# A change to a kernel

A Trainium2 kernel in raw Bass. Each change is traced through the code before it is run; then its result is given, and at the end why.

## The inputs

From the reference program:

~~~python
kernel_name = 'mk_flamingo_gated_d1_seqx_r4_073d47'
~~~

The reference program's inputs, by name, type and shape:

~~~text
x: float32 [32, 128, 256]
ctx_1024: float32 [32, 128, 256]
g_xattn: float32 [1]
g_ffn: float32 [1]
L0_xattn_igate_w: float32 [8, 768]
L0_xattn_igate_b: float32 [8]
L0_xattn_fgate_w: float32 [8, 768]
L0_xattn_fgate_b: float32 [8]
L0_xattn_ln_scale: float32 [256]
L0_ffn_wg: float32 [256, 8]
L0_ffn_w1: float32 [8, 256, 1024]
L0_ffn_b1: float32 [8, 1024]
L0_ffn_w2: float32 [8, 1024, 256]
L0_ffn_b2: float32 [8, 256]
~~~

## The kernel

This version passes the check below. Parts that the changes do not touch are left out, as marked.

~~~python
from contextlib import ExitStack
import concourse.bass as bass
from concourse import mybir
F32 = mybir.dt.float32
F32R = mybir.dt.float32r
BF16 = mybir.dt.bfloat16
I32 = mybir.dt.int32
U32 = mybir.dt.uint32
ALU = mybir.AluOpType
ACT = mybir.ActivationFunctionType
AX_X = mybir.AxisListType.X
P = 128
LN_EPS = 1e-5
NORM_EPS = 1e-6
GATE_EPS = 1e-9
MASKED = -1.0e30
LOWEST = -3.0e38
def flamingo_block(nc, x, ctx_in, g_xattn, g_ffn, igate_w, igate_b, fgate_w, fgate_b, ln_scale,
                   wg, w1, b1, w2, b2, out):
    B, S, D = x.shape
    HEADS = igate_w.shape[0]
    DH = D // HEADS
    DC = D // P
    E, _, HID = w1.shape
    HC = HID // P
    TOP = 2
    N = B * S
    CAP = -(-TOP * N // E)
    assert S == P and HEADS * DH == D and CAP % P == 0 and B % 16 == 0
    GB = 4
    GROUPS = B // GB
    GW = GB * S
    PAIR_TILES = B * HEADS // P
    BT = B // PAIR_TILES
    PARTS = 3
    KA = PARTS * HEADS
    VW = DH + 1
# ... lines 38 to 43 stand in the diff
    UW = UT * P
# ... lines 45 to 51 stand in the diff
    out_rows = out.rearrange("b s d -> (b s) d")
    with ExitStack() as keep:
        def sb(name, shape, dt=F32, stack=keep):
            return stack.enter_context(nc.sbuf_tensor(name, shape, dt))
        def sem(name):
            return keep.enter_context(nc.semaphore(name))
        ident = sb("ident", [P, P])
        ident_bf = sb("ident_bf", [P, P], BF16)
        ones_bf = sb("ones_bf", [P, P], BF16)
        tri_bf = sb("tri_bf", [P, P], BF16)
        w_raw1 = sb("w_raw1", [P, DC, HID])
        w_raw2 = sb("w_raw2", [P, HC, D])
        b1_rows = sb("b1_rows", [E * HC, P])
        b1_cols = sb("b1_cols", [P, E * HC])
        b2_all = sb("b2_all", [P, E, D])
# ... lines 67 to 76 stand in the diff
        q_rows = sb("q_rows", [P, 2, GB, D], stack=cell)
        g_stats = sb("g_stats", [P, GB, 6], stack=cell)
# ... lines 79 to 81 left out
        gate_rows = sb("gate_rows", [2 * HEADS, 3 * D], stack=cell)
# ... lines 83 to 87 left out
        PW = PAIR_TILES * S
# ... lines 89 to 133 left out
        c_in = sb("c_in", [P, 2, GB, D], stack=gates_only)
        gates_only.close()
        x_c = sb("x_c", [P, 4, D], stack=cell)
        c_c = sb("c_c", [P, 4, D], stack=cell)
        x1 = sb("x1", [P, 4, D], stack=cell)
        xn = sb("xn", [P, 4, D], stack=cell)
        cell.close()
        route = ExitStack()
        def rt(name, shape, dt=F32):
            return sb(name, shape, dt, stack=route)
        rmax = rt("rmax", [P, B])
        rz = rt("rz", [P, B, E])
# ... lines 146 to 197 stand in the diff
        xl = sb("xl", [P, 2, DC, UW], F32R)
        hf = sb("hf", [P, 3, UW])
        hh = sb("hh", [P, 2, HC, UW], F32R)
        hl = sb("hl", [P, 2, HC, UW], F32R)
        y_b = sb("y_b", [P, 2, UT, D])
        y_w = sb("y_w", [P, 2, UT, D])
        ps = keep.enter_context(nc.psum_tensor("ps", [P, 8, 512], F32))
# ... lines 205 to 257 left out
        lg_ps = sem("lg_ps")
        lg_done = sem("lg_done")
# ... lines 260 to 265 stand in the diff
        rt_c = sem("rt_c")
        count_ps = sem("count_ps")
        cv_id = sem("cv_id")
        cv_w = sem("cv_w")
        rh_done = sem("rh_done")
        slot_ps = sem("slot_ps")
        slots_done = sem("slots_done")
# ... lines 273 to 277 left out
        xg_ld = [sem("xg_ld0"), sem("xg_ld1")]
# ... lines 279 to 287 left out
        yw_done = sem("yw_done")
# ... lines 289 to 304 left out
        def _(sp):
# ... lines 306 to 345 left out
            def load_qk(i, r):
                pair, t = 2 * i + r, r % 2
# ... lines 348 to 351 left out
                for j in range(NJ):
                    sp.dma_start(q_bd[j * DH:(j + 1) * DH, t, :, j],
                                 qT[j * DH:(j + 1) * DH, :, two].rearrange("p c (b s) -> p c b s", s=S)).then_inc(pe_ld[t], 16)
            def load_z(i, r):
                pair, t = 2 * i + r, r % 2
                slots = slice(2 * t, 2 * t + 2)
                sp.dma_start(z_lhs[PARTS:PARTS + KA, slots],
                             a_dram[bass.ds(2 * pair, 2)].rearrange("b h j s -> (h j) b s")).then_inc(pe_ld[t], 16)
                sp.dma_start(z_rhs[0:PARTS, slots],
                             m_dram[:, bass.ds(2 * pair, 2)].rearrange("j b h s -> j b (h s)")).then_inc(pe_ld[t], 16)
            def pair_rows(rows, pair):
                return rows[bass.ds(2 * pair * S, 2 * S)].rearrange("(b p) d -> p b d", p=P)
            def load_c(i, r):
                pair, t = 2 * i + r, r % 2
                if later(pair, 2):
                    sp.wait_ge(v_ready, 2 * pair - 2)
                sp.dma_start(c_c[:, 2 * t:2 * t + 2], pair_rows(ctx_rows, pair)).then_inc(cc_ld[t], 16)
            def load_x(i, r):
                pair, t = 2 * i + r, r % 2
                if later(pair, 2):
                    sp.wait_ge(x1_done, 2 * pair - 2)
                sp.dma_start(x_c[:, 2 * t:2 * t + 2], pair_rows(x_rows, pair)).then_inc(xc_ld[t], 16)
            def store_rows(i, r):
                pair, t = 2 * i + r, r % 2
# ... lines 376 to 382 stand in the diff
            sp.wait_ge(dump_st, 16)
            load_c(0, 0)
# ... lines 385 to 394 left out
            def pair_step(i, r):
                for stage, lag in ((load_qk, 0), (load_z, 0), (load_c, 0), (load_x, 1), (store_rows, 3)):
                    if live(2 * i + r - lag, B // 2):
                        stage(i, r - lag)
            pair_step(0, 2)
            sp.dma_start(b2_all[:], b2.rearrange("(a e) d -> a e d", a=1).broadcast_to([P, E, D])).then_inc(w_ld, 16)
# ... lines 401 to 406 left out
            pair_step(0, B // 2)
            sp.dma_start(w_raw1[:], w1[0].rearrange("(c p) h -> p c h", p=P)).then_inc(w_ld, 16)
# ... lines 409 to 414 stand in the diff
                sp.dma_start(w_raw1[:], w1[bass.ds(e, 1)].rearrange("e (c p) h -> p (e c) h", p=P)).then_inc(w_ld, 16)
                sp.wait_ge(w2h_done, e)
                sp.wait_ge(w2l_done, e)
                sp.dma_start(w_raw2[:], w2[bass.ds(e, 1)].rearrange("e (k p) d -> p (e k) d", p=P)).then_inc(w_ld, 16)
            sp.wait_ge(y_st, 16 * E * SLOT_TILES)
            for q in range(4):
                rows = slice(q * N // 4, (q + 1) * N // 4)
# ... lines 422 to 424 left out
        def _(pool):
            nc.gpsimd.memset(ident[:], 0.0).then_inc(rt_c, 1)
            nc.gpsimd.memset(tri_bf[:], 1.0).then_inc(rt_c, 1)
            pool.wait_ge(rt_c, 2)
            nc.gpsimd.affine_select(out=ident[:], in_=ident[:], compare_op=ALU.not_equal, fill=1.0, base=0,
                                    pattern=[[-1, P]], channel_multiplier=1).then_inc(const_ready, 1)
# ... lines 431 to 449 left out
            nc.gpsimd.affine_select(out=tri_bf[:], in_=tri_bf[:], compare_op=ALU.is_ge, fill=0.0, base=0,
                                    pattern=[[1, P]], channel_multiplier=-1).then_inc(const_ready, 1)
            pool.wait_ge(rt_c, 5)
            nc.gpsimd.affine_select(out=mask_bf[:], in_=mask_bf[:], compare_op=ALU.is_ge, fill=MASKED, base=0,
                                    pattern=[[0, 4], [1, S]], channel_multiplier=-1).then_inc(const_ready, 1)
            nc.gpsimd.memset(z_lhs[0:PARTS], 1.0).then_inc(const_ready, 1)
            for g in range(2, 4):
                group_rstd(g, g % 2)
                for j in range(PARTS):
                    if (j < 2) == (g == 2):
                        pool.wait_ge(rt_c, 5 + j)
                        nc.gpsimd.affine_select(out=z_rhs[:, 0].rearrange("p (h s) -> p h s", h=HEADS),
                                                in_=z_rhs[:, 0].rearrange("p (h s) -> p h s", h=HEADS),
                                                compare_op=ALU.not_equal, fill=1.0, base=-(PARTS + j),
                                                pattern=[[-PARTS, HEADS], [0, S]], channel_multiplier=1).then_inc(rt_c, 1)
# ... lines 465 to 470 stand in the diff
            def values(i, r):
                b, k = 4 * i + r, r % 2
# ... lines 473 to 478 left out
            def head_rstd(i, r):
# ... lines 480 to 486 left out
                nc.gpsimd.tensor_scalar(h_var[:], h_mv[:, k, 1:2], LN_EPS, None, ALU.add).then_inc(h_pool, 1)
                pool.wait_ge(h_pool, b + 1)
                nc.gpsimd.tensor_tensor(h_rstd[:, k], h_var[:], neg_half[:, 0:1], ALU.pow).then_inc(h_rs, 1)
            def row_rstd(i, r):
# ... lines 491 to 497 left out
                nc.gpsimd.tensor_scalar(x_var[:], x_mv[:, k, 1:2], LN_EPS, None, ALU.add).then_inc(x_pool, 1)
                pool.wait_ge(x_pool, b + 1)
                nc.gpsimd.tensor_tensor(x_rstd[:, k], x_var[:], neg_half[:, 0:1], ALU.pow).then_inc(x_rs, 1)
            def pool_step(i, r):
                for stage, lag in ((row_rstd, 3), (head_rstd, 2), (values, 0)):
                    if live(4 * i + r - lag, B):
                        stage(i, r - lag)
# ... lines 505 to 511 left out
            pool.wait_ge(xn_done, B)
            pool.wait_ge(lg_done, B)
# ... lines 514 to 543 stand in the diff
                pool.wait_ge(ix_done, u + 1)
                pool.sem_inc(waited, 1)
                for j in range(UT):
                    nc.gpsimd.indirect_dma_start(xg[:, k, j], None, xn_dram,
                                                 bass.IndirectOffsetOnAxis(ap=g_ix[:, k, j:j + 1], axis=0)).then_inc(xg_ld[k], 16)
            def scatter(u, k):
                if not isinstance(u, int) or u >= 1:
                    pool.wait_ge(y_st, 16 * UT * u)
                pool.sem_inc(waited, 1)
                nc.gpsimd.tensor_copy(s_ix[:, k], scatter_idx[:, bass.ds(u * UT, UT)]).then_inc(six_done, 1)
                pool.wait_ge(six_done, u + 1)
                for j in range(UT):
                    pool.wait_ge(yw_done, UT * u + j + 1)
                    pool.sem_inc(waited, 1)
                    nc.gpsimd.indirect_dma_start(acc_dram, bass.IndirectOffsetOnAxis(ap=s_ix[:, k, j:j + 1], axis=0),
                                                 y_w[:, k, j], None, compute_op=ALU.add).then_inc(y_st, 16)
# ... lines 560 to 571 left out
        def _(act):
# ... lines 573 to 616 left out
            def copy_xnT(i, r):
# ... lines 618 to 621 left out
                nc.scalar.copy(xnT[:], ps[:, 6, 0:DC * S].rearrange("p (c s) -> p c s", s=S)).then_inc(xnT_done, 1)
            def copy_logits(i, r):
                b = 4 * i + r
                act.wait_ge(lg_ps, b + 1)
                nc.scalar.copy(logits[:, bass.ds(b, 1)].rearrange("p a e -> p (a e)"), ps[:, 7, 0:E]).then_inc(lg_done, 1)
            def act_step(i, r):
                for stage, lag in ((copy_xnT, 5), (decays, 0), (copy_logits, 5)):
                    if live(4 * i + r - lag, B):
                        stage(i, r - lag)
# ... lines 631 to 636 left out
            with act.Fori(2, B // 4) as i:
                for r in range(4):
# ... lines 639 to 646 stand in the diff
                    act.wait_ge(g1_ps, 2 * HC * (e - 1))
                nc.scalar.copy(w1h[:, k], w_raw1[:]).then_inc(w1h_done, 1)
# ... lines 649 to 654 stand in the diff
                    if not isinstance(u, int) or u >= 2:
                        act.wait_ge(g1_ps, HC * (u - 1))
                    nc.scalar.copy(xh[:, k, c], ps[:, c, :]).then_inc(xh_done, 1)
            def gelu(u, par):
                for m in range(HC):
                    act.wait_ge(g1_ps, HC * u + m + 1)
                    slot = (HC * par + m) % 3
                    if not isinstance(u, int) or HC * u + m >= 3:
                        act.wait_ge(hl_done, HC * u + m - 2)
                    b1_c = HC * (u // 2) + m if isinstance(u, int) else None
                    bias = b1_cols[:, b1_c:b1_c + 1] if b1_c is not None else b1_cols[:, bass.ds(b1_at[0] + m, 1)]
                    nc.scalar.activation(hf[:, slot], ps[:, 2 + (HC * par + m) % 3, :], ACT.Gelu, bias=bias).then_inc(gelu_done, 1)
            def weigh_y(u, k):
                for j in range(UT):
                    if j % 2 == 0:
# ... lines 670 to 684 stand in the diff
                if s >= 2:
                    weigh_y(s - 2, s % 2)
        @block.tensor
        def _(pe):
# ... lines 689 to 696 left out
            def turn_ctx(g, k):
                pe.wait_ge(c_ld[k], 16 * ((g - k) // 2) + 16 if isinstance(g, int) else 8 * (g - k) + 16)
                for c in range(DC):
                    if not isinstance(g, int) or g >= 1:
                        pe.wait_ge(kT_done, DC * (g - 1) + c + 1)
                    for b in range(GB):
                        last = nc.tensor.transpose(ps[:, c, b * S:(b + 1) * S], c_in[:, k, b, c * P:(c + 1) * P], ident[:])
                    last.then_inc(kT_ps, 1)
            def turn_q(g, k):
# ... lines 706 to 708 left out
                for c in range(DC):
                    for b in range(GB):
                        last = nc.tensor.transpose(ps[:, 2 + c, b * S:(b + 1) * S], q_rows[:, k, b, c * P:(c + 1) * P], ident[:])
# ... lines 712 to 756 left out
            def head_sums(i, r):
# ... lines 758 to 762 left out
                for h in range(HEADS):
                    last = nc.tensor.matmul(ps[:, 4 + h // 4, (h % 4) * P:(h % 4) * P + VWIN], cT[:, k, h * S:(h + 1) * S],
                                            v_ext[:, k, h * VW:h * VW + VWIN], start=True, stop=True)
                last.then_inc(h_ps, 1)
            def turn_xn(i, r):
# ... lines 768 to 771 left out
                for c in range(DC):
                    last = nc.tensor.transpose(ps[:, 6, c * S:(c + 1) * S], xn[:, r % 4, c * P:(c + 1) * P], ident[:])
                last.then_inc(xnT_ps, 1)
            def router(i, r):
# ... lines 776 to 779 left out
                for c in range(DC):
                    last = nc.tensor.matmul(ps[:, 7, 0:LPAD], xnT[:, c], wg_pad[:, c].rearrange("p r e -> p (r e)"),
                                            start=(c == 0), stop=(c == DC - 1))
                last.then_inc(lg_ps, 1)
            def pe_step(i, r):
                for stage, lag in ((turn_xn, 5), (exponents, 0), (scores, 0), (router, 5), (head_sums, 1)):
                    if live(4 * i + r - lag, B):
                        stage(i, r - lag)
# ... lines 788 to 796 left out
            with pe.Fori(2, B // 4) as i:
                for r in range(4):
# ... lines 799 to 814 stand in the diff
                pe.wait_ge(xg_ld[k], 16 * UT * (u // 2 + 1) if isinstance(u, int) else 8 * UT * (u - k) + 16 * UT)
                for c in range(DC):
                    if not isinstance(u, int) or u >= 1:
                        pe.wait_ge(xl_done, DC * (u - 1) + c + 1)
                    for j in range(UT):
                        last = nc.tensor.transpose(ps[:, c, j * P:(j + 1) * P], xg[:, k, j, c * P:(c + 1) * P], ident[:])
                    last.then_inc(xT_ps, 1)
            def hidden(u, k, wk, par):
# ... lines 823 to 825 left out
                for m in range(HC):
# ... lines 827 to 830 left out
                    for c in range(DC):
                        nc.tensor.matmul(ps[:, bank, :], w1h[:, wk, c, ms], xh[:, k, c], start=(c == 0), stop=False)
                        nc.tensor.matmul(ps[:, bank, :], w1h[:, wk, c, ms], xl[:, k, c], start=False, stop=False)
                        last = nc.tensor.matmul(ps[:, bank, :], w1l[:, wk, c, ms], xh[:, k, c], start=False, stop=(c == DC - 1))
                    last.then_inc(g1_ps, 1)
            def outputs(u, k, wk):
# ... lines 837 to 839 left out
                for j in range(UT):
                    if j % 2 == 0 and (not isinstance(u, int) or u >= 1):
                        pe.wait_ge(yb_done, 2 * (u - 1) + j // 2 + 1)
                    js = slice(j * P, (j + 1) * P)
                    o = ps[:, 5 + j // 2, (j % 2) * D:(j % 2 + 1) * D]
                    for m in range(HC):
                        nc.tensor.matmul(o, hh[:, k, m, js], w2h[:, wk, m], start=(m == 0), stop=False)
                        nc.tensor.matmul(o, hh[:, k, m, js], w2l[:, wk, m], start=False, stop=False)
# ... lines 848 to 854 stand in the diff
                if 1 <= s <= UNITS:
                    hidden(s - 1, (s - 1) % 2, ((s - 1) // 2) % 2, (s - 1) % 3)
# ... lines 857 to 859 left out
        def _(dve):
            nc.vector.memset(q_bd[:], 0.0).then_inc(const_v, 1)
            dve.wait_ge(wT_copied, 2)
            nc.vector.tensor_tensor(gate_wk[:], gate_wT[:, DC:2 * DC], gate_wT[:, 2 * DC:3 * DC], ALU.add).then_inc(wk_ready, 1)
            def stats(g, k):
                dve.wait_ge(x_ld[k], 16 * ((g - k) // 2) + 16 if isinstance(g, int) else 8 * (g - k) + 16)
# ... lines 866 to 870 left out
                for b in range(GB):
                    last = nc.vector.bn_stats(g_stats[:, b], x_in[:, k, b])
                last.then_inc(g_seq, 1)
                dve.wait_ge(g_seq, g + 1)
                dve.sem_inc(waited, 1)
                for b in range(GB):
                    last = nc.vector.bn_aggr(g_mv[:, k, b], g_stats[:, b])
# ... lines 878 to 1048 left out
                    dve_step(i, r)
            for r in range(B, B + LAST_LAG):
# ... lines 1051 to 1144 stand in the diff
                nc.vector.tensor_tensor(w1l[:, k], w_raw1[:], w1h[:, k].bitcast(F32), ALU.subtract).then_inc(w1l_done, 1)
                dve.wait_ge(w2h_done, e + 1)
                nc.vector.tensor_tensor(w2l[:, k], w_raw2[:], w2h[:, k].bitcast(F32), ALU.subtract).then_inc(w2l_done, 1)
            def rest_x(u, k):
                for c in range(DC):
                    dve.wait_ge(xh_done, DC * u + c + 1)
                    nc.vector.tensor_tensor(xl[:, k, c], ps[:, c, :], xh[:, k, c].bitcast(F32), ALU.subtract).then_inc(xl_done, 1)
            def split_h(u, k, par):
                if not isinstance(u, int) or u >= 2:
                    dve.wait_ge(y_ps, 2 * (u - 1))
                for m in range(HC):
# ... lines 1156 to 1159 left out
                    nc.vector.tensor_tensor(hl[:, k, m], hf[:, slot], hh[:, k, m].bitcast(F32), ALU.subtract).then_inc(hl_done, 1)
# ... lines 1161 to 1198 left out
~~~

## The check

Each version is built for the chip and then run in the instruction-level simulator with its race detector on. The run must end, and the outputs must be finite and agree with the reference within bounds. A version can fail by a data race, a semaphore race, a deadlock, NaN or inf, wrong values, a read of memory that it has not written, or a refusal by the build. The simulator fills memory that was never written with NaN and refuses most reads of bytes that still belong to an earlier tile.

## Change 1, to the kernel above

~~~diff
--- before.py
+++ after.py
@@ -38,6 +38,7 @@
     VWIN = 3 * VW
     LPAD = 96
     SLOT_TILES = CAP // P
+    W = E * SLOT_TILES
     KT = TOP * B
     UNITS = 2 * E
     UT = SLOT_TILES // 2
@@ -45,7 +46,7 @@
     gates_dram = nc.dram_tensor("gates_scratch", [2 * HEADS, N], F32, kind="Internal").ap()
     a_dram = nc.dram_tensor("a_scratch", [B, HEADS, PARTS, S], BF16, kind="Internal").ap()
     m_dram = nc.dram_tensor("m_scratch", [PARTS, B, HEADS, S], BF16, kind="Internal").ap()
-    xn_dram = nc.dram_tensor("xn_scratch", [N, D], F32, kind="Internal").ap()
+    xn_dram = nc.dram_tensor("xn_scratch", [N, D + E], F32, kind="Internal").ap()
     acc_dram = nc.dram_tensor("acc_scratch", [N + CAP, D], F32, kind="Internal").ap()
     x_rows = x.rearrange("b s d -> (b s) d")
     ctx_rows = ctx_in.rearrange("b s d -> (b s) d")
@@ -67,10 +68,19 @@
         gx = sb("gx", [P, 2])
         tanh_g = sb("tanh_g", [P, 2])
         logits = sb("logits", [P, B, E])
-        slot_w = sb("slot_w", [P, E * SLOT_TILES])
         gather_idx = sb("gather_idx", [P, E * SLOT_TILES], U32)
         scatter_idx = sb("scatter_idx", [P, E * SLOT_TILES], U32)
         att = ExitStack()
+        rank = sb("rank", [P, B, E], stack=att)
+        reset = sb("reset", [P, E, B], stack=att)
+        iota_i = sb("iota_i", [P, P], I32, stack=att)
+        iota_bf = sb("iota_bf", [P, P], BF16, stack=att)
+        tile_i = sb("tile_i", [P, TOP, B], I32, stack=att)
+        tile1 = sb("tile1", [P, KT], BF16, stack=att)
+        part_i = sb("part_i", [P, 1], I32, stack=att)
+        part_f = sb("part_f", [P, 1], stack=att)
+        dump_i = sb("dump_i", [P, E, SLOT_TILES], I32, stack=att)
+        dump = sb("dump", [P, W], stack=att)
         qT = sb("qT", [P, DC, N], stack=att)
         kT = sb("kT", [P, DC, N], stack=att)
         cell = ExitStack()
@@ -146,52 +156,48 @@
         rexp = rt("rexp", [P, B, E])
         rsum = rt("rsum", [P, B])
         rrec = rt("rrec", [P, B])
-        score = rt("score", [P, B, E])
+        score = rt("score", [P, TOP, B, E])
         best = rt("best", [P, TOP, B])
-        req = rt("req", [P, B, E])
-        rkey = rt("rkey", [P, B, E])
+        req = rt("req", [P, TOP, B, E])
+        rkey = rt("rkey", [P, TOP, B, E])
         kmax = rt("kmax", [P, TOP, B])
-        score2 = rt("score2", [P, B, E])
-        chosen = rt("chosen", [P, B, E])
-        rank = rt("rank", [P, B, E])
-        onehot = rt("onehot", [P, E, TOP, B], BF16)
-        reset = rt("reset", [P, E, KT])
+        chosen = rt("chosen", [P, TOP, B, E])
+        onehot = rt("onehot", [P, TOP, E, B], BF16)
         gsum = rt("gsum", [P, B])
         gclip = rt("gclip", [P, B])
         grec = rt("grec", [P, B])
         gval = rt("gval", [P, TOP, B])
-        gw_t = rt("gw_t", [P, KT])
-        before = rt("before", [P, E * KT])
-        loc0 = rt("loc0", [P, E * KT])
-        loc = rt("loc", [P, E, KT])
-        locsel = rt("locsel", [P, E, KT])
-        pos = rt("pos", [P, KT])
+        gw_t = rt("gw_t", [P, TOP, B])
+        gw_e = rt("gw_e", [P, TOP, B, E])
+        gw_all = rt("gw_all", [P, B, E])
+        before = rt("before", [P, TOP, E, B])
+        apart = rt("apart", [P, TOP, E, B])
+        after = rt("after", [P, E, B])
+        loc = rt("loc", [P, TOP, E, B])
+        locsel = rt("locsel", [P, TOP, E, B])
         pos_i = rt("pos_i", [P, KT], I32)
         row_i = rt("row_i", [P, KT], I32)
         col_i = rt("col_i", [P, KT], I32)
-        row_f = rt("row_f", [P, KT])
-        col_f = rt("col_f", [P, KT])
         col_b = rt("col_b", [P, KT])
         col_s = rt("col_s", [P, KT])
-        token1 = rt("token1", [P, TOP, B])
-        token_i = rt("token_i", [P, TOP, B], I32)
-        iota_i = rt("iota_i", [P, P], I32)
-        iota_f = rt("iota_f", [P, P])
-        colhot = rt("colhot", [P, KT, E * SLOT_TILES])
-        dump_i = rt("dump_i", [P, E, SLOT_TILES], I32)
-        dump = rt("dump", [P, E * SLOT_TILES])
-        slot_t = rt("slot_t", [P, E * SLOT_TILES])
-        empty = rt("empty", [P, E * SLOT_TILES])
-        dumped = rt("dumped", [P, E * SLOT_TILES])
-        rowhot = qT[:].rearrange("p c n -> p (c n)").rearrange("p (k r) -> p k r", r=P)
-        colval = kT[:].rearrange("p c n -> p (c n)").rearrange("p (k r) -> p k r", r=P)
+        QK = KT // 4
+        iota_rep = rt("iota_rep", [P, QK, P], BF16)
+        row_rep = rt("row_rep", [P, 4, QK, P], BF16)
+        rowhot = rt("rowhot", [P, KT, P], BF16)
+        colhot = rt("colhot", [P, KT, W], BF16)
+        colval = rt("colval", [P, KT, 2, W], BF16)
+        slot_n = rt("slot_n", [P, 2, W])
+        slot_t = rt("slot_t", [P, W])
+        empty = rt("empty", [P, W])
+        dumped = rt("dumped", [P, W])
         route.close()
         att.close()
         w1h = sb("w1h", [P, 2, DC, HID], F32R)
         w1l = sb("w1l", [P, 2, DC, HID], F32R)
         w2h = sb("w2h", [P, 2, HC, D], F32R)
         w2l = sb("w2l", [P, 2, HC, D], F32R)
-        xg = sb("xg", [P, 2, UT, D])
+        xg = sb("xg", [P, 2, UT, D + E])
+        w_u = sb("w_u", [P, 4, UT])
         g_ix = sb("g_ix", [P, 2, UT], U32)
         s_ix = sb("s_ix", [P, 2, UT], U32)
         xh = sb("xh", [P, 2, DC, UW], F32R)
@@ -260,6 +266,15 @@
         x1_st = [sem("x1_st0"), sem("x1_st1")]
         xn_st = [sem("xn_st0"), sem("xn_st1")]
         dump_st = sem("dump_st")
+        top_v = sem("top_v")
+        gw_v = sem("gw_v")
+        pos_v = [sem("pos_v0"), sem("pos_v1")]
+        oh_done = sem("oh_done")
+        hot_v = sem("hot_v")
+        row_done = sem("row_done")
+        rep_done = sem("rep_done")
+        gw_st = sem("gw_st")
+        wu_done = sem("wu_done")
         rt_v = sem("rt_v")
         rt_a = sem("rt_a")
         rt_p = sem("rt_p")
@@ -376,7 +391,7 @@
                 sp.wait_ge(x1_done, 2 * pair + 2)
                 sp.dma_start(pair_rows(acc_dram, pair), x1[:, 2 * t:2 * t + 2]).then_inc(x1_st[t], 16)
                 sp.wait_ge(xn_done, 2 * pair + 2)
-                sp.dma_start(pair_rows(xn_dram, pair), xn[:, 2 * t:2 * t + 2]).then_inc(xn_st[t], 16)
+                sp.dma_start(pair_rows(xn_dram, pair)[:, :, 0:D], xn[:, 2 * t:2 * t + 2]).then_inc(xn_st[t], 16)
             load_gates(0)
             sp.wait_ge(qT_done, GROUPS)
             sp.wait_ge(kT_done, DC * GROUPS)
@@ -409,6 +424,8 @@
             pair_step(0, B // 2 + 1)
             sp.dma_start(w_raw2[:], w2[0].rearrange("(k p) d -> p k d", p=P)).then_inc(w_ld, 16)
             pair_step(0, B // 2 + 2)
+            sp.wait_ge(gw_v, 7)
+            sp.dma_start(xn_dram[:, D:D + E].rearrange("(b p) e -> p b e", p=P), gw_all[:]).then_inc(gw_st, 16)
             with sp.Fori(1, E) as e:
                 sp.wait_ge(w1h_done, e)
                 sp.wait_ge(w1l_done, e)
@@ -465,6 +482,19 @@
             with pool.Fori(2, GROUPS // 2) as i:
                 for k in range(2):
                     group_rstd(2 * i + k, k)
+            nc.gpsimd.iota(iota_i[:], pattern=[[1, P]], base=0, channel_multiplier=0).then_inc(rt_p, 1)
+            nc.gpsimd.iota(tile_i[:], pattern=[[0, TOP], [1, B]], base=1, channel_multiplier=0).then_inc(rt_p, 1)
+            nc.gpsimd.iota(part_i[:], pattern=[[0, 1]], base=0, channel_multiplier=1).then_inc(rt_p, 1)
+            nc.gpsimd.iota(dump_i[:], pattern=[[0, E], [1, SLOT_TILES]], base=N + P, channel_multiplier=SLOT_TILES).then_inc(rt_p, 1)
+            for e in range(E):
+                nc.gpsimd.memset(rank[:, :, e:e + 1], float(E - e)).then_inc(rt_p, 1)
+            nc.gpsimd.memset(reset[:], 1.0).then_inc(rt_p, 1)
+            pool.wait_ge(rt_p, 5 + E)
+            nc.gpsimd.memset(reset[:, :, 0:1], 0.0).then_inc(rt_p, 1)
+            nc.gpsimd.tensor_copy(iota_bf[:], iota_i[:]).then_inc(rt_p, 1)
+            nc.gpsimd.tensor_copy(tile1[:], tile_i[:].rearrange("p k b -> p (k b)")).then_inc(rt_p, 1)
+            nc.gpsimd.tensor_copy(part_f[:], part_i[:]).then_inc(rt_p, 1)
+            nc.gpsimd.tensor_copy(dump[:], dump_i[:].rearrange("p e j -> p (e j)")).then_inc(rt_p, 1)
             pool.wait_ge(rt_c, 8)
             for k in range(1, 4):
                 nc.gpsimd.tensor_copy(z_rhs[:, k], z_rhs[:, 0]).then_inc(const_ready, 1)
@@ -514,30 +544,21 @@
             for k in range(2):
                 pool.wait_ge(xn_st[k], 16 * (B // 4))
                 pool.wait_ge(x1_st[k], 16 * (B // 4))
-            nc.gpsimd.iota(iota_i[:], pattern=[[1, P]], base=0, channel_multiplier=0).then_inc(rt_p, 1)
-            nc.gpsimd.iota(token_i[:], pattern=[[0, TOP], [S, B]], base=1, channel_multiplier=1).then_inc(rt_p, 1)
-            nc.gpsimd.iota(dump_i[:], pattern=[[0, E], [1, SLOT_TILES]], base=N + 1, channel_multiplier=SLOT_TILES).then_inc(rt_p, 1)
-            for e in range(E):
-                nc.gpsimd.memset(rank[:, :, e:e + 1], float(E - e)).then_inc(rt_p, 1)
-            nc.gpsimd.memset(reset[:], 1.0).then_inc(rt_p, 1)
-            pool.wait_ge(rt_p, 12)
-            nc.gpsimd.memset(reset[:, :, 0:1], 0.0).then_inc(rt_p, 1)
-            nc.gpsimd.tensor_copy(iota_f[:], iota_i[:]).then_inc(rt_p, 1)
-            nc.gpsimd.tensor_copy(token1[:], token_i[:]).then_inc(rt_p, 1)
-            nc.gpsimd.tensor_copy(dump[:], dump_i[:].rearrange("p e j -> p (e j)")).then_inc(rt_p, 1)
+            nc.gpsimd.tensor_copy(iota_rep[:], iota_bf[:].unsqueeze(1).broadcast_to([P, QK, P])).then_inc(rep_done, 1)
             for q in range(4):
-                pool.wait_ge(rt_v, 33 + q)
-                ks = slice(q * KT // 4, (q + 1) * KT // 4)
-                nc.gpsimd.tensor_tensor(colval[:, ks, E * SLOT_TILES:],
-                                        colhot[:, ks, :], gw_t[:, ks].unsqueeze(2).broadcast_to([P, KT // 4, E * SLOT_TILES]),
-                                        ALU.mult).then_inc(cv_w, 1)
-            pool.wait_ge(slots_done, 3)
+                pool.wait_ge(hot_v, q + 1)
+                ks = slice(q * QK, (q + 1) * QK)
+                nc.gpsimd.tensor_tensor(colval[:, ks, 0], colhot[:, ks], tile1[:, ks].unsqueeze(2).broadcast_to([P, QK, W]),
+                                        ALU.mult).then_inc(cv_id, 1)
+            pool.wait_ge(slots_done, 2)
+            pool.wait_ge(gw_st, 16)
             for k in range(2):
                 pool.wait_ge(xn_st[k], 16 * (B // 4))
             pool.wait_ge(dump_st, 16)
             def gather(u, k):
                 if not isinstance(u, int) or u >= 2:
                     pool.wait_ge(xT_ps, 2 * (u - 1))
+                    pool.wait_ge(wu_done, u - 1)
                     pool.wait_ge(xg_ld[k], 8 * UT * (u - k))
                 pool.sem_inc(waited, 1)
                 nc.gpsimd.tensor_copy(g_ix[:, k], gather_idx[:, bass.ds(u * UT, UT)]).then_inc(ix_done, 1)
@@ -639,8 +660,14 @@
                     act_step(i, r)
             for r in range(B, B + LAST_LAG):
                 act_step(0, r)
-            act.wait_ge(rt_v, 2)
+            act.wait_ge(top_v, 2)
             nc.scalar.activation(rexp[:], rz[:], ACT.Exp).then_inc(rt_a, 1)
+            for q in range(4):
+                ks = slice(q * QK, (q + 1) * QK)
+                act.wait_ge(pos_v[q // 2], 6 + q // 2)
+                nc.scalar.copy(row_rep[:, q], row_i[:, ks].unsqueeze(2).broadcast_to([P, QK, P])).then_inc(row_done, 1)
+                act.wait_ge(hot_v, q + 1)
+                nc.scalar.mul(colval[:, ks, 1], colhot[:, ks], part_f[:, 0:1]).then_inc(cv_w, 1)
             def split_w(e, k):
                 act.wait_ge(w_ld, 32 * e + 48)
                 if not isinstance(e, int) or e >= 2:
@@ -649,6 +676,11 @@
                 if not isinstance(e, int) or e >= 2:
                     act.wait_ge(y_ps, 2 * 2 * (e - 1))
                 nc.scalar.copy(w2h[:, k], w_raw2[:]).then_inc(w2h_done, 1)
+            def keep_weights(u, k):
+                act.wait_ge(xg_ld[k], 16 * UT * (u // 2 + 1) if isinstance(u, int) else 8 * UT * (u - k) + 16 * UT)
+                if not isinstance(u, int) or u >= 4:
+                    act.wait_ge(yw_done, UT * (u - 3))
+                nc.scalar.copy(w_u[:, u % 4], xg[:, k, :, D + u // 2]).then_inc(wu_done, 1)
             def round_x(u, k):
                 for c in range(DC):
                     act.wait_ge(xT_ps, DC * u + c + 1)
@@ -670,15 +702,16 @@
                         act.wait_ge(yb_done, 2 * u + j // 2 + 1)
                     if not isinstance(u, int) or u >= 2:
                         act.wait_ge(y_st, 16 * UT * (u - 1))
-                    scale = slot_w[:, bass.ds(u * UT + j, 1)]
-                    nc.scalar.mul(y_w[:, k, j], y_b[:, k, j], scale).then_inc(yw_done, 1)
+                    nc.scalar.mul(y_w[:, k, j], y_b[:, k, j], w_u[:, u % 4, j:j + 1]).then_inc(yw_done, 1)
             b1_at = [0]
             act.wait_ge(slot_ps, 1)
-            act.wait_ge(slots_done, 3)
+            act.wait_ge(slots_done, 2)
+            act.wait_ge(gw_st, 16)
             for s in range(UNITS + 2):
                 if s < UNITS and s % 2 == 0:
                     split_w(s // 2, (s // 2) % 2)
                 if s < UNITS:
+                    keep_weights(s, s % 2)
                     round_x(s, s % 2)
                 if 1 <= s <= UNITS:
                     gelu(s - 1, (s - 1) % 3)
@@ -799,16 +832,17 @@
                     pe_step(i, r)
             for r in range(B, B + LAST_LAG):
                 pe_step(0, r)
-            pe.wait_ge(rt_v, 21)
-            oh = onehot[:].rearrange("p e k b -> p (e k b)")
-            nc.tensor.matmul(ps[:, 0, :], ones_bf[:], oh, start=True, stop=True).then_inc(count_ps, 1)
-            nc.tensor.matmul(ps[:, 1, :], tri_bf[:], oh, start=True, stop=True).then_inc(count_ps, 1)
+            for k in range(TOP):
+                pe.wait_ge(oh_done, k + 1)
+                oh = onehot[:, k].rearrange("p e b -> p (e b)")
+                nc.tensor.matmul(ps[:, 2 * k, 0:E * B], ones_bf[:], oh, start=True, stop=True)
+                nc.tensor.matmul(ps[:, 2 * k + 1, 0:E * B], tri_bf[:], oh, start=True, stop=True).then_inc(count_ps, 1)
             for q in range(4):
                 pe.wait_ge(cv_id, q + 1)
                 pe.wait_ge(cv_w, q + 1)
                 pe.wait_ge(rh_done, q + 1)
-                for kt in range(q * KT // 4, (q + 1) * KT // 4):
-                    last = nc.tensor.matmul(ps[:, 2, 0:2 * E * SLOT_TILES], rowhot[:, kt], colval[:, kt],
+                for kt in range(q * QK, (q + 1) * QK):
+                    last = nc.tensor.matmul(ps[:, 4, 0:2 * W], rowhot[:, kt], colval[:, kt].rearrange("p a w -> p (a w)"),
                                             start=(kt == 0), stop=(kt == KT - 1))
             last.then_inc(slot_ps, 1)
             def turn_x(u, k):
@@ -848,7 +882,7 @@
                         last = nc.tensor.matmul(o, hl[:, k, m, js], w2h[:, wk, m], start=False, stop=(m == HC - 1))
                     if j % 2 == 1:
                         last.then_inc(y_ps, 1)
-            pe.wait_ge(slots_done, 3)
+            pe.wait_ge(slots_done, 2)
             for s in range(UNITS + 2):
                 if s < UNITS:
                     turn_x(s, s % 2)
@@ -1051,94 +1085,159 @@
                 dve_step(0, r)
             def over(t, n=E):
                 return t.unsqueeze(2).broadcast_to([P, B, n])
-            dve.wait_ge(rt_p, 12 + 4)
+            dve.wait_ge(rt_p, E + 10)
             dve.wait_ge(lg_done, B)
             for k in range(2):
                 dve.wait_ge(xn_st[k], 16 * (B // 4))
-            nc.vector.tensor_reduce(rmax[:], logits[:], AX_X, ALU.max).then_inc(rt_v, 1)
+                dve.wait_ge(x1_st[k], 16 * (B // 4))
+            nc.vector.tensor_reduce(rmax[:], logits[:], AX_X, ALU.max).then_inc(top_v, 1)
+            dve.wait_ge(top_v, 1)
+            nc.vector.tensor_tensor(rz[:], logits[:], over(rmax[:]), ALU.subtract).then_inc(top_v, 1)
+            dve.wait_ge(rt_a, 1)
+            nc.vector.tensor_reduce(rsum[:], rexp[:], AX_X, ALU.add).then_inc(top_v, 1)
+            dve.wait_ge(top_v, 3)
+            nc.vector.reciprocal(rrec[:], rsum[:]).then_inc(top_v, 1)
+            dve.wait_ge(top_v, 4)
+            nc.vector.tensor_tensor(score[:, 0], rexp[:], over(rrec[:]), ALU.mult).then_inc(top_v, 1)
+            def top_best(k):
+                dve.wait_ge(top_v, 5 + 6 * k)
+                nc.vector.tensor_reduce(best[:, k], score[:, k], AX_X, ALU.max).then_inc(top_v, 1)
+            def top_equal(k):
+                dve.wait_ge(top_v, 6 + 6 * k)
+                nc.vector.tensor_tensor(req[:, k], score[:, k], over(best[:, k]), ALU.is_equal).then_inc(top_v, 1)
+            def top_key(k):
+                dve.wait_ge(top_v, 7 + 6 * k)
+                nc.vector.tensor_tensor(rkey[:, k], req[:, k], rank[:], ALU.mult).then_inc(top_v, 1)
+            def top_rank(k):
+                dve.wait_ge(top_v, 8 + 6 * k)
+                nc.vector.tensor_reduce(kmax[:, k], rkey[:, k], AX_X, ALU.max).then_inc(top_v, 1)
+            def top_chosen(k):
+                dve.wait_ge(top_v, 9 + 6 * k)
+                nc.vector.tensor_tensor(chosen[:, k], rank[:], over(kmax[:, k]), ALU.is_equal).then_inc(top_v, 1)
+            def top_onehot(k):
+                dve.wait_ge(top_v, 10 + 6 * k)
+                nc.vector.tensor_copy(onehot[:, k].rearrange("p e b -> p b e"), chosen[:, k]).then_inc(oh_done, 1)
+                if k == 0:
+                    nc.vector.scalar_tensor_tensor(out=score[:, 1], in0=chosen[:, 0], scalar=-2.0, in1=score[:, 0],
+                                                   op0=ALU.mult, op1=ALU.add).then_inc(top_v, 1)
+            def pos_before(k):
+                dve.wait_ge(count_ps, k + 1)
+                nc.vector.tensor_tensor_scan(before[:, k].rearrange("p e b -> p (e b)"), reset[:].rearrange("p e b -> p (e b)"),
+                                             ps[:, 2 * k, 0:E * B], 0.0, ALU.mult, ALU.add).then_inc(pos_v[k], 1)
+            def pos_apart(k):
+                dve.wait_ge(pos_v[k], 1)
+                nc.vector.scalar_tensor_tensor(out=apart[:, k], in0=before[:, k], scalar=-1.0,
+                                               in1=ps[:, 2 * k, 0:E * B].rearrange("p (e b) -> p e b", b=B),
+                                               op0=ALU.add, op1=ALU.subtract).then_inc(pos_v[k], 1)
+            def pos_after():
+                dve.wait_ge(pos_v[1], 2)
+                nc.vector.tensor_tensor(after[:], apart[:, 1], before[:, 0, :, B - 1:B].broadcast_to([P, E, B]),
+                                        ALU.add).then_inc(pos_v[1], 1)
+            def pos_all(k):
+                dve.wait_ge(pos_v[k], 2 + k)
+                nc.vector.tensor_tensor(loc[:, k], (apart[:, 0], after[:])[k],
+                                        ps[:, 2 * k + 1, 0:E * B].rearrange("p (e b) -> p e b", b=B), ALU.add).then_inc(pos_v[k], 1)
+            def pos_own(k):
+                dve.wait_ge(pos_v[k], 3 + k)
+                nc.vector.tensor_tensor(locsel[:, k], loc[:, k], onehot[:, k], ALU.mult).then_inc(pos_v[k], 1)
+            def pos_sum(k):
+                dve.wait_ge(pos_v[k], 4 + k)
+                with nc.allow_low_precision(reason="whole numbers below 2 ** 24"):
+                    nc.vector.tensor_reduce(pos_i[:, k * B:(k + 1) * B], locsel[:, k].rearrange("p e b -> p b e"), AX_X,
+                                            ALU.add).then_inc(pos_v[k], 1)
+            def pos_cut(k):
+                kb = slice(k * B, (k + 1) * B)
+                dve.wait_ge(pos_v[k], 5 + k)
+                nc.vector.tensor_scalar(row_i[:, kb], pos_i[:, kb], SLOT_TILES.bit_length() - 1, None,
+                                        ALU.arith_shift_right).then_inc(pos_v[k], 1)
+                nc.vector.tensor_scalar(col_i[:, kb], pos_i[:, kb], SLOT_TILES - 1, None, ALU.bitwise_and)
+                nc.vector.tensor_scalar(col_b[:, kb], kmax[:, k], -float(SLOT_TILES), float(W), ALU.mult, ALU.add).then_inc(pos_v[k], 1)
+            def pos_column(k):
+                kb = slice(k * B, (k + 1) * B)
+                dve.wait_ge(pos_v[k], 7 + k)
+                nc.vector.tensor_tensor(col_s[:, kb], col_i[:, kb], col_b[:, kb], ALU.add).then_inc(pos_v[k], 1)
+            def hot_columns(q):
+                ks = slice(q * QK, (q + 1) * QK)
+                dve.wait_ge(pos_v[q // 2], 8 + q // 2)
+                nc.vector.tensor_tensor(colhot[:, ks], iota_bf[:, 0:W].unsqueeze(1).broadcast_to([P, QK, W]),
+                                        col_s[:, ks].unsqueeze(2).broadcast_to([P, QK, W]), ALU.is_equal).then_inc(hot_v, 1)
+            def hot_rows(q):
+                dve.wait_ge(rep_done, 1)
+                dve.wait_ge(row_done, q + 1)
+                nc.vector.tensor_tensor(rowhot[:, q * QK:(q + 1) * QK], iota_rep[:], row_rep[:, q], ALU.is_equal).then_inc(rh_done, 1)
+            def weight_sum():
+                nc.vector.tensor_tensor(gsum[:], best[:, 0], best[:, 1], ALU.add).then_inc(gw_v, 1)
+            def weight_clip():
+                dve.wait_ge(gw_v, 1)
+                nc.vector.tensor_scalar(gclip[:], gsum[:], GATE_EPS, None, ALU.max).then_inc(gw_v, 1)
+            def weight_rec():
+                dve.wait_ge(gw_v, 2)
+                nc.vector.reciprocal(grec[:], gclip[:]).then_inc(gw_v, 1)
+            def weight_share():
+                dve.wait_ge(gw_v, 3)
+                nc.vector.tensor_tensor(gval[:], best[:], grec[:].unsqueeze(1).broadcast_to([P, TOP, B]), ALU.mult).then_inc(gw_v, 1)
+            def weight_gate():
+                dve.wait_ge(gw_v, 4)
+                nc.vector.tensor_scalar(gw_t[:], gval[:], tanh_g[:, 1:2], None, ALU.mult).then_inc(gw_v, 1)
+            def weight_place():
+                dve.wait_ge(gw_v, 5)
+                nc.vector.tensor_tensor(gw_e[:].rearrange("p k b e -> p (k b) e"), chosen[:].rearrange("p k b e -> p (k b) e"),
+                                        gw_t[:].rearrange("p k b -> p (k b)").unsqueeze(2).broadcast_to([P, KT, E]),
+                                        ALU.mult).then_inc(gw_v, 1)
+            def weight_add():
+                dve.wait_ge(gw_v, 6)
+                nc.vector.tensor_tensor(gw_all[:], gw_e[:, 0], gw_e[:, 1], ALU.add).then_inc(gw_v, 1)
+            for stage in (top_best, top_equal, top_key, top_rank, top_chosen, top_onehot):
+                stage(0)
+            top_best(1)
+            top_equal(1)
+            pos_before(0)
+            top_key(1)
+            pos_apart(0)
+            top_rank(1)
+            pos_all(0)
+            top_chosen(1)
+            dve.wait_ge(top_v, 16)
+            pos_own(0)
+            top_onehot(1)
+            pos_sum(0)
+            weight_sum()
+            pos_cut(0)
+            weight_clip()
+            pos_column(0)
+            pos_before(1)
+            hot_columns(0)
+            pos_apart(1)
+            weight_rec()
+            hot_columns(1)
+            pos_after()
+            hot_rows(0)
+            pos_all(1)
+            weight_share()
+            hot_rows(1)
+            pos_own(1)
+            weight_gate()
+            pos_sum(1)
+            weight_place()
+            pos_cut(1)
+            weight_add()
+            pos_column(1)
+            for q in range(2, 4):
+                hot_columns(q)
+            for q in range(2, 4):
+                hot_rows(q)
+            dve.wait_ge(slot_ps, 1)
+            nc.vector.tensor_copy(slot_n[:].rearrange("p a w -> p (a w)"), ps[:, 4, 0:2 * W]).then_inc(rt_v, 1)
             dve.wait_ge(rt_v, 1)
-            nc.vector.tensor_tensor(rz[:], logits[:], over(rmax[:]), ALU.subtract).then_inc(rt_v, 1)
-            dve.wait_ge(rt_a, 1)
-            nc.vector.tensor_reduce(rsum[:], rexp[:], AX_X, ALU.add).then_inc(rt_v, 1)
+            nc.vector.scalar_tensor_tensor(out=slot_t[:], in0=slot_n[:, 0], scalar=float(S), in1=slot_n[:, 1], op0=ALU.mult,
+                                           op1=ALU.add).then_inc(rt_v, 1)
+            nc.vector.tensor_scalar(empty[:], slot_n[:, 0], 0.0, None, ALU.is_equal).then_inc(rt_v, 1)
+            dve.wait_ge(rt_v, 2)
+            nc.vector.tensor_scalar(gather_idx[:], slot_t[:], -float(P), 0.0, ALU.add, ALU.max).then_inc(slots_done, 1)
             dve.wait_ge(rt_v, 3)
-            nc.vector.reciprocal(rrec[:], rsum[:]).then_inc(rt_v, 1)
+            nc.vector.tensor_tensor(dumped[:], empty[:], dump[:], ALU.mult).then_inc(rt_v, 1)
             dve.wait_ge(rt_v, 4)
-            nc.vector.tensor_tensor(score[:], rexp[:], over(rrec[:]), ALU.mult).then_inc(rt_v, 1)
-            for k, sc in ((0, score), (1, score2)):
-                at = 5 + 7 * k
-                dve.wait_ge(rt_v, at)
-                nc.vector.tensor_reduce(best[:, k], sc[:], AX_X, ALU.max).then_inc(rt_v, 1)
-                dve.wait_ge(rt_v, at + 1)
-                nc.vector.tensor_tensor(req[:], sc[:], over(best[:, k]), ALU.is_equal).then_inc(rt_v, 1)
-                dve.wait_ge(rt_v, at + 2)
-                nc.vector.tensor_tensor(rkey[:], req[:], rank[:], ALU.mult).then_inc(rt_v, 1)
-                dve.wait_ge(rt_v, at + 3)
-                nc.vector.tensor_reduce(kmax[:, k], rkey[:], AX_X, ALU.max).then_inc(rt_v, 1)
-                dve.wait_ge(rt_v, at + 4)
-                nc.vector.tensor_tensor(chosen[:], rank[:], over(kmax[:, k]), ALU.is_equal).then_inc(rt_v, 1)
-                dve.wait_ge(rt_v, at + 5)
-                nc.vector.tensor_copy(onehot[:, :, k].rearrange("p e b -> p b e"), chosen[:]).then_inc(rt_v, 1)
-                if k == 0:
-                    nc.vector.scalar_tensor_tensor(out=score2[:], in0=chosen[:], scalar=-2.0, in1=score[:],
-                                                   op0=ALU.mult, op1=ALU.add).then_inc(rt_v, 1)
-            nc.vector.tensor_tensor(gsum[:], best[:, 0], best[:, 1], ALU.add).then_inc(rt_v, 1)
-            dve.wait_ge(rt_v, 19)
-            nc.vector.tensor_scalar(gclip[:], gsum[:], GATE_EPS, None, ALU.max).then_inc(rt_v, 1)
-            dve.wait_ge(rt_v, 20)
-            nc.vector.reciprocal(grec[:], gclip[:]).then_inc(rt_v, 1)
-            dve.wait_ge(rt_v, 21)
-            nc.vector.tensor_tensor(gval[:], best[:], grec[:].unsqueeze(1).broadcast_to([P, TOP, B]), ALU.mult).then_inc(rt_v, 1)
-            dve.wait_ge(rt_v, 22)
-            nc.vector.tensor_scalar(gw_t[:], gval[:].rearrange("p k b -> p (k b)"), tanh_g[:, 1:2], None, ALU.mult).then_inc(rt_v, 1)
-            dve.wait_ge(count_ps, 1)
-            nc.vector.tensor_tensor_scan(before[:], reset[:].rearrange("p e k -> p (e k)"), ps[:, 0, :], 0.0,
-                                         ALU.mult, ALU.add).then_inc(rt_v, 1)
-            dve.wait_ge(rt_v, 24)
-            nc.vector.scalar_tensor_tensor(out=loc0[:], in0=before[:], scalar=-1.0, in1=ps[:, 0, :],
-                                           op0=ALU.add, op1=ALU.subtract).then_inc(rt_v, 1)
-            dve.wait_ge(rt_v, 25)
-            dve.wait_ge(count_ps, 2)
-            nc.vector.tensor_tensor(loc[:].rearrange("p e k -> p (e k)"), loc0[:], ps[:, 1, :], ALU.add).then_inc(rt_v, 1)
-            dve.wait_ge(rt_v, 26)
-            nc.vector.tensor_tensor(locsel[:], loc[:], onehot[:].rearrange("p e k b -> p e (k b)"), ALU.mult).then_inc(rt_v, 1)
-            dve.wait_ge(rt_v, 27)
-            nc.vector.tensor_reduce(pos[:], locsel[:].rearrange("p e k -> p k e"), AX_X, ALU.add).then_inc(rt_v, 1)
-            dve.wait_ge(rt_v, 28)
-            nc.vector.tensor_copy(pos_i[:], pos[:]).then_inc(rt_v, 1)
-            dve.wait_ge(rt_v, 29)
-            shift = SLOT_TILES.bit_length() - 1
-            nc.vector.tensor_scalar(row_i[:], pos_i[:], shift, None, ALU.arith_shift_right)
-            nc.vector.tensor_scalar(col_i[:], pos_i[:], SLOT_TILES - 1, None, ALU.bitwise_and).then_inc(rt_v, 1)
-            dve.wait_ge(rt_v, 30)
-            nc.vector.tensor_copy(row_f[:], row_i[:])
-            nc.vector.tensor_copy(col_f[:], col_i[:])
-            nc.vector.tensor_scalar(col_b[:], kmax[:].rearrange("p k b -> p (k b)"), -float(SLOT_TILES), float(E * SLOT_TILES),
-                                    ALU.mult, ALU.add).then_inc(rt_v, 1)
-            dve.wait_ge(rt_v, 31)
-            nc.vector.tensor_tensor(col_s[:], col_f[:], col_b[:], ALU.add).then_inc(rt_v, 1)
-            dve.wait_ge(rt_v, 32)
-            Q = KT // 4
-            W = E * SLOT_TILES
-            tok = token1[:].rearrange("p k b -> p (k b)")
-            for q in range(4):
-                ks = slice(q * Q, (q + 1) * Q)
-                nc.vector.tensor_tensor(colhot[:, ks], iota_f[:, 0:W].unsqueeze(1).broadcast_to([P, Q, W]),
-                                        col_s[:, ks].unsqueeze(2).broadcast_to([P, Q, W]), ALU.is_equal).then_inc(rt_v, 1)
-                nc.vector.tensor_tensor(rowhot[:, ks], iota_f[:].unsqueeze(1).broadcast_to([P, Q, P]),
-                                        row_f[:, ks].unsqueeze(2).broadcast_to([P, Q, P]), ALU.is_equal).then_inc(rh_done, 1)
-                dve.wait_ge(rt_v, 33 + q)
-                nc.vector.tensor_tensor(colval[:, ks, 0:W], colhot[:, ks],
-                                        tok[:, ks].unsqueeze(2).broadcast_to([P, Q, W]), ALU.mult).then_inc(cv_id, 1)
-            dve.wait_ge(slot_ps, 1)
-            nc.vector.tensor_copy(slot_w[:], ps[:, 2, W:2 * W]).then_inc(slots_done, 1)
-            nc.vector.tensor_copy(slot_t[:], ps[:, 2, 0:W]).then_inc(rt_v, 1)
-            dve.wait_ge(rt_v, 37)
-            nc.vector.tensor_scalar(gather_idx[:], slot_t[:], -1.0, 0.0, ALU.add, ALU.max).then_inc(slots_done, 1)
-            nc.vector.tensor_scalar(empty[:], slot_t[:], 0.0, None, ALU.is_equal).then_inc(rt_v, 1)
-            dve.wait_ge(rt_v, 38)
-            nc.vector.tensor_tensor(dumped[:], empty[:], dump[:], ALU.mult).then_inc(rt_v, 1)
-            dve.wait_ge(rt_v, 39)
-            nc.vector.scalar_tensor_tensor(out=scatter_idx[:], in0=slot_t[:], scalar=-1.0, in1=dumped[:],
+            nc.vector.scalar_tensor_tensor(out=scatter_idx[:], in0=slot_t[:], scalar=-float(P), in1=dumped[:],
                                            op0=ALU.add, op1=ALU.add).then_inc(slots_done, 1)
             def split_w(e, k):
                 dve.wait_ge(w1h_done, e + 1)
~~~

### Trace

1. Hunks in order.
- `W` defined; `xn_dram` rows widen to `D + E`.
- `slot_w` is dropped; `rank`, `reset`, `iota_i`, `dump*` move to stack `att`, where `iota_bf`, `tile*`, `part_*` are new.
- Route tensors gain a TOP axis; `rowhot`, `colval` leave the qT/kT bytes; `iota_rep`, `row_rep`, `slot_n`, `gw_e`, `gw_all` are new; `xg` widens; `w_u` is new.
- New semaphores: `top_v`, `gw_v`, `pos_v[2]`, `oh_done`, `hot_v`, `row_done`, `rep_done`, `gw_st`, `wu_done`.
- SP: xn store cut to columns 0:D; weights stored to D:D+E.
- Pool: constants built early; `iota_rep`; colval id half; gather waits on `wu_done`.
- Act: `row_rep`, colval half 1, `keep_weights`, `weigh_y` scale from `w_u`; `slots_done` 3 becomes 2.
- PE: counts per k in banks 0-3, slots in bank 4.
- DVE: the whole routing section is rewritten.

2. Sizes. The old `wait_ge(rt_p, 12)` counted three iotas, E memsets and one reset, so E = 8. The old count filled `ps[:, 0, :]`, E*2*B = 512, so B = 32. Then N = 4096, CAP = 1024, SLOT_TILES = 8, W = 64, KT = 64, QK = 16, UT = 4, UNITS = 16.

3. Space. The route's large tensors are 4 + 16 + 16 + 8 + 16 KiB, with about 30 KiB of small ones; `att` adds about 4 KiB to qT and kT. The grand total needs left-out lines and cannot be formed. From printed shapes, att plus route is near 158 KiB, against the roughly 208 KiB usable per partition that the Trainium skill's SBUF page gives. Nothing printed points to an overflow.

4. `rt_p`. Four iotas, eight memsets and the reset give 13 = `5 + E`, the Pool wait. Five more give 18 = `E + 10`, the DVE wait. So `rank`, `reset`, `iota_bf` and `dump` are complete before DVE reads them. These tensors lie at the bottom of `att`, so no cell or route tensor shares their bytes at the early write.

5. Does `iota_rep` read `iota_bf` unordered? Both are Pool instructions with no direct wait on `rt_p` 18. Each core serves its own 16 partitions in order, and neither instruction crosses partitions. In between, `pool.wait_ge(x_pool, b + 1)` waits for completion of later Pool instructions. Act's read of `part_f` and Pool's read of `tile1` sit behind `hot_v`, raised by DVE after `rt_p` 18.

6. Route bytes over cell bytes. The DVE writes follow `lg_done` B, `xn_st` and the added `x1_st`, each 16*8 for 8 stores per slot. Pool's `iota_rep` follows the same three conditions and `xn_done` B, printed just above it. Act writes `rexp` after `top_v` 2 and `row_rep` after `pos_v`. The stores that read `x1` and `xn` have landed by then.

7. `top_v`. rmax 1, rz 2, rsum 3, rrec 4, score 5. For k=0: best 6, equal 7, key 8, rank 9, chosen 10, then score[1] 11. For k=1 the waits 11..15 give 12..16. Each wait `5 + 6*k + n` names the immediately preceding link. `top_onehot(1)` waits 16. All increments are DVE's, in order.

8. `pos_v`. k=0: before 1, apart 2, all 3, own 4, sum 5, row_i 6, col_b 7, column 8. k=1 has `pos_after` as 3, so row_i is 7, col_b 8, column 9. Act's wait `6 + q // 2` gives 6 and 7, exactly row_i; `hot_columns` waits 8 and 9. `col_i` carries no increment, but `col_b` follows it on the same strict-FIFO engine and `pos_column` waits for col_b.

9. PE and PSUM. k=0 writes banks 0 and 1, k=1 banks 2 and 3. The PSUM page makes a collision a matter of bank and quadrant, so different banks are clear. Slots accumulate alone in bank 4 with one start at kt=0. `count_ps` rides on the second matmul, and matmuls complete in order. Each DVE instruction takes one PSUM input: `pos_apart` pairs SBUF `before` with PSUM, `pos_all` pairs SBUF `apart` or `after` with PSUM. Bank 4's earlier head sums were consumed before `oh_done`.

10. Can the interleaving deadlock? `pos_before(1)` waits `count_ps` 2, which needs `oh_done` 2, issued earlier by `top_onehot(1)`. `hot_rows(0)` needs row_done 1, from pos_v0 6. `hot_rows(1)` needs row_done 2, so Act must pass `hot_v` 1, raised by `hot_columns(0)`. `hot_rows(2)` needs hot_v 2 and pos_v1 7; `hot_rows(3)` needs hot_v 3. All come earlier in DVE order. SP waits `gw_v` 7 after its last row store (pair 18-3 = 15), and the DVE chain needs nothing that SP issues later.

11. Values. Position for k=1 is its own cumulative count plus `before[:, 0, :, B-1:B]`, the first-choice total; that matches the old (k b) scan. Column = 64 - 8*(8-e) + (pos & 7) = 8e + (pos & 7). Rows up to 127, tiles 1..32 and partitions 0..127 are exact in bf16; a row of 128 or more cannot round below 128. `slot_t` = 128(b+1)+p; minus 128 gives the token. An empty slot gives -128, clamped to 0 for the gather; its scatter index is -128 + N + 128 + 8p + j, at most N + 1023, inside `N + CAP`. An empty slot now carries token 0's weight instead of zero, but lands in those dump rows with finite data.

12. Operand legality. `col_s` adds int32 and fp32; the VectorE page says integers are converted to fp32. `pos_sum` writes I32 inside `allow_low_precision`, with whole numbers below 2^24. `row_rep` and the colval halves use ordinary broadcast or strided SBUF patterns; Pool touches no PSUM.

13. Weights path. `gw_v`: sum 1, clip 2, rec 3, share 4, gate 5, place 6, add 7. `chosen[:, 1]` is complete by `top_v` 16. The weight store follows DVE's `xn_st` waits; Pool gathers only after `gw_st` 16, `xn_st` and `slots_done` 2. So every byte of a 264-column row is written before it is read.

14. `w_u`. `keep_weights(u)` copies column `D + u // 2`, the expert of unit u. Gather u=2 waits `wu_done` 1, so unit 0 has been copied; u=15 waits 14, units 0..13. Slot reuse at u=4 waits yw_done 4, which is `weigh_y(0)`, run at step 2. `weigh_y(u)` waits `yb_done`, which depends on gelu(u), later on Act than the copy. Act already needed gather(s) in step s through `xT_ps`, so no new cycle appears; Pool's loop itself is left out.

15. Overlay by `w1h` onward. Act waits `slot_ps`, `slots_done` 2 and `gw_st` 16. Exactly two increments remain, `gather_idx` and `scatter_idx`, the latter behind `dumped`. Reads of `rank`, `dump`, `gw_all`, `rowhot` and `colval` are therefore over. PE and Pool also changed to 2; no printed wait keeps 3. `rt_v` at the end runs 1..4 consistently.

16. Weighing. No fault remains in the printed lines. The riskiest new access is Act's read of `xg[:, k, :, D + u // 2]` beside Pool's refill, closed by `pool.wait_ge(wu_done, u - 1)`. Residual doubt lies in the unprinted space total and in builder checks on the mixed-dtype operands. The forecast is that the version will pass.

Verdict before the run: it passes the check (chance of passing: 86 in 100).

### Result

The version passed the check.

## Why change 1 passed

A near version deadlocked:

~~~text
DeadlockException: Deadlock detected!
simulate(): machine quiescent with 26 timeline(s) still parked — deadlock:
  core 0 I-1368: parked on SemWait { wait: SyncWait { sync_type: semaphore, id: 170, ant_name: Some("top_v"), wait_mode: sem_ge_imm, wait_value: Some(2), wait_reg: None }, receive_overhead_ns: 8 }
  core 0 I-2705: parked on SemWait { wait: SyncWait { sync_type: semaphore, id: 174, ant_name: Some("oh_done"), wait_mode: sem_ge_imm, wait_value: Some(1), wait_reg: None }, receive_overhead_ns: 29 }
[cut]
~~~

From that version to this one:

~~~diff
--- before.py
+++ after.py
@@ -1086,5 +1086,5 @@
             def over(t, n=E):
                 return t.unsqueeze(2).broadcast_to([P, B, n])
-            dve.wait_ge(rt_p, E + 11)
+            dve.wait_ge(rt_p, E + 10)
             dve.wait_ge(lg_done, B)
             for k in range(2):
~~~

The Pool prologue now builds the constants that DVE's routing reads, counted on one semaphore, and that count is where the near version broke. With E = 8, four iotas, eight `rank` memsets and the `reset` memset make 13, the value of `pool.wait_ge(rt_p, 5 + E)`. The second `reset` memset and four `tensor_copy` calls add five. The 18 increments equal `dve.wait_ge(rt_p, E + 10)`: DVE starts its routing only when `rank`, `reset`, `iota_bf` and `dump` are complete, and the wait can be met.

The near version asked for `E + 11`, which is 19. Nothing else printed increments `rt_p`, and this wait is the only line that differs from the version that passed, so DVE stops there; its own parked line is cut. The printed lines fit: I-1368 waits for `top_v` 2, the Act wait before `rexp`, which only DVE raises with `rz`; I-2705 waits for `oh_done` 1, the PE wait before the count matmuls, raised by DVE's `top_onehot(0)`. The rule comes from the code: a `wait_ge` on a counter must not exceed the increments that can reach it.

Past that line, `top_v`, `pos_v` and `gw_v` each wait for the preceding link, and `slots_done` 2 matches its two increments.

On a chip. No chip run of this version is shown, and a pass in the simulator leaves that open.

The trace in hindsight. The forecast was right. Step 4 decided it: 13, then 18, against `E + 10`, the very line where the near version broke. Step 16 ranked the `xg` refill as riskiest instead; no run shown leaves that wait out. Step 3 could not form the space total, step 9 took bank 4's earlier readers from left-out lines, and step 14 left Pool's gather loop open. The pass settles, for the build and simulator, the space and the mixed-dtype operands that step 16 doubted.

To carry over. When constant setup moves to an earlier block and gains instructions, recount every increment of its semaphore and compare the total with each wait on it, since a wait one too high parks the consumer and every engine behind it.
